# A change to a kernel

A Trainium2 kernel in raw Bass for eight cores. Each change is traced through the code before it is run; then its result is given, and at the end why.

## The inputs

From the reference program:

~~~python
kernel_name = 'mk_seq_preln_d1_jaxref_2048_a7bc33'
def setup_inputs(seed: int = 0):
    np.random.seed(seed)
    _w = jnp.asarray
    def _L0_attn_setup():
        import jax, jax.numpy as jnp
        import numpy as np
        import math
        B, T, D = (2, 2048, 2048)
        H, G, DQ, DV = (16, 4, 128, 128)
        REP = H // G
        ROPE_THETA = 10000.0
        def _rope(x):
            t = x.shape[2]
            inv_freq = 1.0 / ROPE_THETA ** (jnp.arange(0, DQ, 2, dtype=jnp.float32) / DQ)
            freqs = jnp.arange(t, dtype=jnp.float32)[:, None] * inv_freq[None, :]
            freqs = jnp.repeat(freqs, 2, axis=-1)
            cos, sin = (jnp.cos(freqs), jnp.sin(freqs))
            x2 = x.reshape(*x.shape[:-1], DQ // 2, 2)
            rot = jnp.stack([-x2[..., 1], x2[..., 0]], axis=-1).reshape(x.shape)
            return x * cos + rot * sin
        def _alibi(t):
            slopes = 2.0 ** (-jnp.arange(1, H + 1, dtype=jnp.float32) * 8.0 / H)
            pos = jnp.arange(t, dtype=jnp.float32)
            diff = jnp.abs(pos[:, None] - pos[None, :])
            return -diff[None, :, :] * slopes[:, None, None]
        key = jax.random.key(seed)
        ks = jax.random.split(key, 5)
        s = 0.02
        return {'hidden_states': jax.random.normal(ks[0], (B, T, D), jnp.float32), 'Wq': jax.random.normal(ks[1], (D, H * DQ), jnp.float32) * s, 'Wk': jax.random.normal(ks[2], (D, G * DQ), jnp.float32) * s, 'Wv': jax.random.normal(ks[3], (D, G * DV), jnp.float32) * s, 'Wo': jax.random.normal(ks[4], (H * DV, D), jnp.float32) * s, 'bo': jnp.zeros((D,), jnp.float32)}
    _L0_attn_in = _L0_attn_setup()
    def _L0_ffn_setup():
        import jax, jax.numpy as jnp
        import numpy as np
        GROUP_SIZE = 64
        def ternary_quant(w_fp32, g=GROUP_SIZE):
            w = w_fp32.astype(jnp.bfloat16)
            w_g = w.reshape(-1, g)
            scale = jnp.clip(jnp.mean(jnp.abs(w_g), axis=-1, keepdims=True), 1e-08, None)
            q = jnp.clip(jnp.round(w_g / scale), -1, 1)
            w_hat = (q * scale).reshape(w.shape)
            return w + jax.lax.stop_gradient(w_hat - w)
        def rms_norm(x):
            eps = jnp.finfo(x.dtype).eps.astype(jnp.float32)
            xf = x.astype(jnp.float32)
            inv = jax.lax.rsqrt(jnp.mean(xf * xf, axis=-1, keepdims=True) + eps)
            return (xf * inv).astype(x.dtype)
        key = jax.random.key(seed)
        k1, k2, k3 = jax.random.split(key, 3)
        B, S, D = (2, 2048, 2048)
        H = 4 * D
        x = jax.random.normal(k1, (B, S, D), dtype=jnp.float32).astype(jnp.bfloat16)
        w_gate_up = jax.random.normal(k2, (2 * H, D), dtype=jnp.float32) * 0.02
        w_proj = jax.random.normal(k3, (D, H), dtype=jnp.float32) * 0.02
        return {'x': x, 'w_gate_up': w_gate_up, 'w_proj': w_proj}
    _L0_ffn_in = _L0_ffn_setup()
    _d = {
        "L0_attn_hidden_states": _L0_attn_in["hidden_states"],
        "L0_attn_Wq": _L0_attn_in["Wq"],
        "L0_attn_Wk": _L0_attn_in["Wk"],
        "L0_attn_Wv": _L0_attn_in["Wv"],
        "L0_attn_Wo": _L0_attn_in["Wo"],
        "L0_attn_bo": _L0_attn_in["bo"],
        "L0_ffn_w_gate_up": _L0_ffn_in["w_gate_up"],
        "L0_ffn_w_proj": _L0_ffn_in["w_proj"],
    }
    _x0 = _d["L0_attn_hidden_states"]
    _d["L0_attn_hidden_states"] = jax.random.normal(jax.random.fold_in(jax.random.key(seed), 1), (2, 4096, 2048), dtype=_x0.dtype)
    del _x0
    return _d
~~~

## The kernel

This version passes the check below. Parts that the changes do not touch are left out, as marked.

~~~python
import numpy as np
import ml_dtypes
from contextlib import ExitStack
import concourse.bass as bass
import concourse.mybir as mybir
F32 = mybir.dt.float32
BF16 = mybir.dt.bfloat16
AF = mybir.ActivationFunctionType
ALU = mybir.AluOpType
AX = mybir.AxisListType
BF = ml_dtypes.bfloat16
SOFTCAP = 30.0
ROPE_THETA = 10000.0
LN_EPS = 1e-5
RMS_EPS = float(np.finfo(np.float32).eps)
SCALE_MIN = float(np.float32(BF(1e-8)))
T, D, H, G, HFF = 4096, 2048, 16, 4, 8192
DC = D // 128
NT, NCH = T // 128, T // 512
ORDER = (2, 0, 3, 4, 1, 5, 6, 7)
NSTEP = 144
NSLOT = 8
OWN = 128 * NSLOT
GW = G * 128
REP = H // G
# ... lines 26 to 28 left out
NBLK = NB1 + DC * 4
BASE = 16512
KB = 1024
CS = 1.0 / (SOFTCAP * float(np.sqrt(128.0)))
SLOPES = [float(np.float32(2.0) ** np.float32(-(h + 1) * 8.0 / H)) for h in range(H)]
def tiles_of(lane):
    return [lane + 4 * k for k in range(8)] + [t for t in range(NT) if t % 4 != lane]
def quad(b):
    return (b, 8 + 3 * b, 9 + 3 * b, 10 + 3 * b)
def wo_dc(n):
    return n if n < DC else 2 * DC - 1 - n
def wo_slot(n):
    return n % 6 if n < DC else (wo_slot(2 * DC - 1 - n) if n < DC + 6 else wo_slot(n - 6))
def wo_loaded(n):
    return n < DC or n >= DC + 6
def wo_count(n):
    return sum(1 for k in range(n + 1) if wo_loaded(k) and wo_slot(k) == wo_slot(n))
GROUPS = ([(blk, tc) for tc in range(2) for blk in range(4)]
          + [(blk, tc) for blk in range(4, NB1) for tc in range(2)])
def done(blk):
    if blk < 4:
        return 5 + blk
    return 2 * blk + 2 if blk < NB1 else 2 * NB1 + blk - NB1 + 1
def gate_count(blk, tc):
    return blk + 1 + tc if blk >= 4 else 2 * tc + blk // 2 + 1
def up_count(blk, tc):
    return blk + tc if blk >= 5 else 2 * tc + blk // 2 + 1
def chunk_items(ci, kinds):
    return [(kind, ci, i) for kind in kinds for i in range(4)]
ITEMS = (chunk_items(0, "TK") + chunk_items(1, "TK") + chunk_items(0, "V") + chunk_items(1, "V")
         + [("Q", 1, h) for h in range(H)] + chunk_items(2, "TKV") + chunk_items(3, "TKV")
         + chunk_items(4, "TKV") + [("Q", 4, h) for h in range(H)]
         + chunk_items(5, "TKV") + chunk_items(6, "TKV") + chunk_items(7, "TKV"))
NPRE = 28
NFRONT = 4
SHARE = [4, 4, 4, 12]
for n_items, n_steps in ((12, 7), (40, 28), (12, 20), (12, 24)):
    SHARE += [n_items * (i + 1) // n_steps - n_items * i // n_steps for i in range(n_steps)]
SHARE += [0] * (NSTEP - len(SHARE))
STEPS = [(k, g, b) for k in range(NSLOT) for g in range(G) for b in range(k + 1)]
WFIRST = 176
WBESIDE = 14
def wo_quarter(w):
    i = w - WFIRST
    return divmod(i // 2, 4) if i >= 0 and i % 2 == 0 and i // 2 < 4 * WBESIDE else None
def place(item):
    return ITEMS.index(item)
def ended(item):
    return sum(1 for it in ITEMS[:place(item) + 1] if it[0] != "T")
def roped(item):
    return sum(1 for it in ITEMS[:place(item)] if it[0] in "KQ")
def valued(item):
    return sum(1 for it in ITEMS[:place(item)] if it[0] == "V")
def queried(item):
    return sum(1 for it in ITEMS[:place(item)] if it[0] == "Q")
def first_bank(item):
    return sum(2 if it[0] == "T" else 1 for it in ITEMS[:place(item)])
BANK_USE = [(it, j) for it in ITEMS for j in range(2 if it[0] == "T" else 1)]
def step_items(n):
    first = NPRE + sum(SHARE[:n])
    return ITEMS[first:first + SHARE[n]]
def diagonals(w):
    return sum(1 for v in range(w + 1) if STEPS[v // 2][0] == STEPS[v // 2][2])
def half_items(w):
    items = step_items(w // 2)
    cut = (len(items) + 1) // 2
    return items[cut:] if w % 2 else items[:cut]
def last_rotation(ci):
    return ("Q", ci, H - 1) if ci in (1, 4) else ("K", ci, 3)
def bf16_parts(v):
    v = np.asarray(v, dtype=np.float32)
    hi = v.astype(BF)
    r = v - hi.astype(np.float32)
    mid = r.astype(BF)
    return [hi, mid, (r - mid.astype(np.float32)).astype(BF)]
def x_slot(n):
    return n % 4 if n < 8 else n % 2
def x_count(n):
    return sum(1 for m in range(n + 1) if x_slot(m) == x_slot(n))
def x_before(n):
    return max([m for m in range(n) if x_slot(m) == x_slot(n)], default=-1)
def host_inputs(ins):
# ... lines 111 to 115 left out
    wv = np.asarray(ins["Wv"], dtype=np.float32).reshape(DC, 128, GW)
    wvt = np.ascontiguousarray(wv.transpose(1, 0, 2)).reshape(128, DC * GW)
    wq = np.asarray(ins["Wq"], dtype=np.float32).reshape(DC, 128, H, 128)[:, :, :, split]
# ... lines 119 to 130 left out
    for r, part in enumerate(bf16_parts(slope)):
        biasq[:, r], biasq[:, 3 + r] = part[:, None], part[:, None]
    for r, part in enumerate(bf16_parts(-slope[:, None] * p[None, :].astype(np.float32))):
# ... lines 134 to 136 left out
    for c in range(8):
# ... lines 138 to 141 left out
        xs = x[b][order, :]
        ang = order.astype(np.float64)[None, :] * inv[:, None]
        cos_fm = np.concatenate([np.cos(ang), np.cos(ang)]).astype(np.float32)
        sin_fm = np.concatenate([np.sin(ang), -np.sin(ang)]).astype(np.float32)
        near = np.array([tiles[t] - tiles[0] for t in quad(0)])
        dist = (128 * near[None, :, None] + p[:, None, None] - p[None, None, :]).reshape(128, 512)
        biask = np.zeros((4, 32, 8, 128), dtype=BF)
        biask[:, 0:3] = (128 * near[:, None] - 512 * np.arange(8)[None, :]).astype(BF)[:, None, :, None]
        biask[:, 3:6] = p.astype(BF)
        biask[:, 6:9] = 1.0
        biask = biask.reshape(128, 1024)
        in_maps.append(dict(
            x_all=xs, wq=wqt, wk=wkt, wv=wvt,
            wo=wot, bo_fm=bo_fm, wt=wt,
            cos_fm=cos_fm, sin_fm=sin_fm,
            ident=np.eye(128, dtype=BF), ones_sq=np.ones((128, 128), dtype=BF),
            blk4=np.kron(np.eye(32, dtype=np.float32), np.ones((4, 4), dtype=np.float32)).astype(BF),
            x_ofm=np.ascontiguousarray(
                xs[:OWN, :].T.reshape(128, DC, OWN).transpose(1, 0, 2)).reshape(D, OWN),
            biask=biask, biasq=biasq, causal=(dist <= 0).astype(BF),
        ))
    return in_maps
def assemble(results):
    out = np.empty((2, T, D), dtype=np.float32)
    for c in range(8):
        b, lane = c // 4, c % 4
        qall = (np.array(tiles_of(lane)[:NSLOT])[:, None] * 128 + np.arange(128)[None, :]).reshape(-1)
        out[b, qall, :] = results[c]["out_fm"].reshape(DC, 128, OWN).transpose(2, 1, 0).reshape(OWN, D)
    return out
SEMS = ("const wk0 wk1 wk2 wk3 wv atab tab xt0 xt1 xt2 xt3 wq0 wq1 wq2 bns bna half vareps rstd lnout ltp levac proj rope vevac "
        "qk tanh expo mask pv cevac dcopy recip ctx "
        "wo0 wo1 wo2 wo3 wo4 wo5 xin0 xin1 xin2 xin3 womm wores x1copy x1sq x1stat s2small s2rs ln2 x1store "
        "raw0 raw1 raw2 raw3 wpart wtot wsc wabs wsgn wmask wmul wq grp gate up sq sqmm "
        "r2small r2ln r2rs x1ld0 x1ld1 oscale oadd out0 out1").split()
def unit_stats(u):
    if u < 8:
        return (2 * u, 2 * u + 1)
    return (2 * u - 2, 2 * u - 1) if u >= 9 else ()
class Prog:
    pass
def build():
    nc = bass.Bass("TRN2", target_bir_lowering=False)
    P = Prog()
    P.nc = nc
    top = ExitStack()
    EI, EO = "ExternalInput", "ExternalOutput"
    ap = {}
    for n_, sh, dt_, kd in [
        ("x_all", [T, D], F32, EI),
        ("wq", [H * 128, DC * 128], F32, EI), ("wk", [G * 128, D], F32, EI),
        ("wv", [128, DC * GW], F32, EI), ("wo", [H * 128, D], F32, EI),
        ("bo_fm", [128, DC], F32, EI),
        ("wt", [NBLK * 128, 2048], F32, EI), ("x_ofm", [D, OWN], F32, EI),
        ("cos_fm", [128, T], F32, EI), ("sin_fm", [128, T], F32, EI),
        ("ident", [128, 128], BF16, EI), ("ones_sq", [128, 128], BF16, EI), ("blk4", [128, 128], BF16, EI),
        ("biask", [128, 1024], BF16, EI), ("biasq", [128, H * 128], BF16, EI), ("causal", [128, 512], BF16, EI),
        ("out_fm", [D, OWN], F32, EO),
        ("x1s", [D, OWN], F32, "Internal"),
    ]:
        ap[n_] = nc.dram_tensor(n_, sh, dt_, kind=kd).ap()
    P.ap = ap
    P.s = {s: top.enter_context(nc.semaphore(s)) for s in SEMS}
    P.pq = top.enter_context(nc.psum_tensor("pq4", [128, 2048], F32))
    P.p4 = top.enter_context(nc.psum_tensor("pf4t", [128, 512], F32))
    P.p5 = top.enter_context(nc.psum_tensor("pf5t", [128, 512], F32))
    P.p6 = top.enter_context(nc.psum_tensor("pf6t", [128, 512], F32))
    P.p7 = top.enter_context(nc.psum_tensor("pf7t", [128, 512], F32))
    b = {}
    P.b = b
    def at(off, name, shape, dtype):
        b[name] = nc.alloc_sbuf_tensor_at(name, shape, dtype, offset=BASE + off)
        size = shape[1] * (4 if dtype == F32 else 2)
        end = off + (size + 31) // 32 * 32
        assert BASE + end <= 229344, name
        return end
# ... lines 217 to 238 left out
    for n_ in ("cos", "sin"):
# ... lines 240 to 258 left out
    for n_ in ("smm", "smv", "smr", "tmpw0"):
# ... lines 260 to 268 left out
    for i in (0, 1):
        o = at(o, f"wpart{i}", [128, 128], F32)
    for i in range(4):
        o = at(o, f"wsc{i}", [128, 128], BF16)
        o = at(o, f"wth{i}", [128, 128], BF16)
    for i in (0, 1):
        o = at(o, f"sq{i}", [128, OWN], BF16)
    o = at(o, "ln2x", [128, DC * OWN], BF16)
    for i in range(4):
        o = at(o, f"raw{i}", [128, 2048], BF16)
    for i in range(4):
        o = at(o, f"aw{i}", [128, 2048], BF16)
    o = at(o, "hn", [128, NH2 * OWN], BF16)
    o = at(9 * KB, "rbc", [128, OWN], F32)
    for i in (0, 1):
        o = at(o, f"x1l{i}", [128, OWN], F32)
        o = at(o, f"obuf{i}", [128, 512], F32)
    block = top.enter_context(nc.Block())
    block.tensor(lambda e: pe_program(e, P))
    block.scalar(lambda e: act_program(e, P))
    block.vector(lambda e: dve_program(e, P))
    block.gpsimd(lambda e: pool_program(e, P))
    block.sync(lambda e: sp_program(e, P))
    top.close()
    return nc
def pf(P, i, tw=512):
    if i < 4:
        return P.pq[:, i * 512: i * 512 + tw]
    return (P.p4, P.p5, P.p6, P.p7)[i - 4][:, 0:tw]
def own(P, name, dc, tc):
    return P.b[name][:, dc * OWN + tc * 512: dc * OWN + tc * 512 + 512]
def x1_tile(P, dc, tc):
    o = tc * 512 * DC + dc * 512
    return P.b["x1"][:, o:o + 512]
def key_tile(P, g, st):
    o = (st // 4) * 2048 + g * 512 + (st % 4) * 128
    return P.b["kfm"][:, o:o + 128]
def value_tile(P, st):
    o = (7 - st // 4) * 2048 + (st % 4) * 512
    return P.b["vtm"][:, o:o + 512]
def q_cols(P, k, g):
    o = k * 2048 + g * 512
    return P.b["qctx"][:, o:o + 512]
def ctx_half(P, hc, tc):
    return P.b["qctx"][:, tc * 8192:(tc + 1) * 8192].rearrange("p (k f) -> p k f", f=2048)[:, :, hc * 128:hc * 128 + 128]
def lnfm(P, ci):
    return P.b["lnfm1" if ci == 0 else "lnfm0"]
def probs(P, w, i):
    return P.b[f"pr{w % 4}"][:, i * 512:(i + 1) * 512]
def chunk(P, k, c):
    return P.b[f"aw{k % 4}"][:, c * 128:(c + 1) * 128]
def sum_bank(P, k):
    return pf(P, (6 if k < 4 else 4) + k % 2)
def pe_program(e, P):
    s, b, pq = P.s, P.b, P.pq
    ident, ones = b["ident_sb"], b["ones_sq_sb"]
    e.wait_ge(s["const"], 64)
    def wait_bank(u):
        if u >= 2:
            (kind, ci, i), j = BANK_USE[u - 2]
            if kind == "T":
                e.wait_ge(s["levac"], 2 * (4 * ci + i) + j + 1)
            elif kind == "V":
                e.wait_ge(s["vevac"], valued((kind, ci, i)) + 1)
            else:
                e.wait_ge(s["rope"], 4 * roped((kind, ci, i)) + 3)
    def project(item):
        kind, ci, i = item
        u = first_bank(item)
        ln = lnfm(P, ci)
        if kind == "T":
            n = 4 * ci + i
            e.wait_ge(s["lnout"], n + 1)
            for j in range(2):
                wait_bank(u + j)
                tp = pf(P, 6 + (u + j) % 2).bitcast(BF16)
                for c in range(8):
                    m = e.transpose(tp[:, c * 128:(c + 1) * 128],
                                    b[f"ln1tm{n % 2}"][:, (8 * j + c) * 128:(8 * j + c + 1) * 128], ident[:])
                m.then_inc(s["ltp"], 1)
            return
        bank = pf(P, 6 + u % 2)
        wait_bank(u)
        if kind == "Q":
            n = queried(item)
            e.wait_ge(s[f"wq{n % 3}"], 16 * (n // 3 + 1))
            for dc in range(DC):
                m = e.matmul(bank, b[f"wqh{n % 3}"][:, dc * 128:(dc + 1) * 128], ln[:, dc * 512:(dc + 1) * 512],
                             start=(dc == 0), stop=(dc == DC - 1))
        elif kind == "K":
            if i == 0:
                e.wait_ge(s["levac"], 8 * ci + 8)
            if ci == 0:
                e.wait_ge(s[f"wk{i}"], 16)
            for dc in range(DC):
                m = e.matmul(bank, b["wkb"][:, i * D + dc * 128: i * D + dc * 128 + 128],
                             ln[:, dc * 512:(dc + 1) * 512], start=(dc == 0), stop=(dc == DC - 1))
        else:
            if ci == 0 and i == 0:
                e.wait_ge(s["wv"], 16)
            for dc in range(DC):
                m = e.matmul(bank, ln[:, dc * 512 + i * 128: dc * 512 + i * 128 + 128],
                             b["wvb"][:, dc * GW:(dc + 1) * GW], start=(dc == 0), stop=(dc == DC - 1))
        m.then_inc(s["proj"], 1)
# ... lines 373 to 387 left out
    def scores(w):
# ... lines 389 to 394 left out
        for j in range(2):
            r = 32 * (2 * half + j)
            e.matmul(pf(P, 2 * half + j), b["biask_sb"][r:r + 32, (k - bq) * 128:(k - bq + 1) * 128],
                     b["biasq_sb"][r:r + 32, g * 512:(g + 1) * 512], start=True, stop=False)
        e.wait_ge(s["rope"], 4 * roped(("Q", 4 if k >= 4 else 1, 4 * g + 3)) + 4)
        last = max(ORDER.index(st // 4) for st in quad(bq))
        e.wait_ge(s["rope"], 4 * roped(("K", last, g)) + 4)
# ... lines 402 to 424 left out
    for item in ITEMS[:NPRE]:
# ... lines 426 to 445 left out
    e.wait_ge(s["ctx"], 32)
    def block_sum(k):
        e.wait_ge(s["wabs"], k + 1)
        if k == 4:
            e.wait_ge(s["s2small"], 6)
        if k >= 2:
            e.wait_ge(s["wsc"], 2 * (k - 2) + 1)
        for c in range(4):
            m = e.matmul(sum_bank(P, k), b["blk4_sb"][:], b[f"aw{k % 4}"][:, c * 512:(c + 1) * 512],
                         start=(c == 0), stop=(c == 3))
        m.then_inc(s["wtot"], 1)
    def ln2_stat(n):
        dc = n % DC
        e.wait_ge(s["x1copy"], n + 1)
        if n == DC:
            e.wait_ge(s["s2small"], 2)
        e.matmul(pf(P, 4), b["ones_sq_sb"][:], b[f"x1b{n % 2}"][:], start=(dc == 0), stop=(dc == DC - 1))
        e.wait_ge(s["x1sq"], n + 1)
        e.matmul(pf(P, 5), b["ones_sq_sb"][:], b[f"x1q{n % 2}"][:], start=(dc == 0), stop=(dc == DC - 1)
                 ).then_inc(s["x1stat"], 1)
    for n in range(DC, 2 * DC):
# ... lines 467 to 481 left out
    def square_sum(hc):
        e.wait_ge(s["sq"], hc + 1)
        if hc == 0:
            e.wait_ge(s["wsc"], 8)
        for tc in range(2):
            m = e.matmul(pf(P, 6 + tc), b["ones_sq_sb"][:], b[f"sq{hc % 2}"][:, tc * 512: tc * 512 + 512],
                         start=(hc == 0), stop=(hc == NH2 - 1))
        m.then_inc(s["sqmm"], 1)
    for g, (blk, tc) in enumerate(GROUPS):
        if tc == 0 or blk < 4:
            e.wait_ge(s["wq"], blk + 1)
        if g < 4:
            e.wait_ge(s["wores"], 29 + g)
        else:
            pb, pt = GROUPS[g - 4]
            if pb % 2:
                e.wait_ge(s["up"], up_count(pb, pt))
            else:
                e.wait_ge(s["gate"], gate_count(pb, pt))
        for c in range(DC):
            if g == 0 or g == 4:
                e.wait_ge(s["ln2"], 32 * tc + 2 * c + 2)
            m = e.matmul(pf(P, g % 4), chunk(P, blk, c), own(P, "ln2x", c, tc), start=(c == 0), stop=(c == DC - 1))
            if c == (12 if blk < 4 else 4) and tc == 1 and blk >= 1:
                block_sum(blk + 3)
            if c == 8:
                if g == 0:
                    ln2_stat(30)
                    ln2_stat(31)
                if blk >= 4 and blk % 2 == 0 and tc == 0:
                    square_sum(blk // 2 - 2)
        m.then_inc(s["grp"], 1)
    for k in range(NB1, NBLK):
        db, sb = divmod(k - NB1, 4)
        e.wait_ge(s["wq"], k + 1)
        if sb == 0:
            if db == 0:
                e.wait_ge(s["gate"], gate_count(NB1 - 2, 1))
            elif db == 1:
                e.wait_ge(s["up"], up_count(NB1 - 1, 1))
            else:
                e.wait_ge(s["oscale"], 2 * (db - 1))
        for c in range(16):
            hc = 16 * sb + c
            for tc in range(2):
                if db == 0 and c == 15:
                    e.wait_ge(s["up"], up_count(2 * hc + 1, tc))
                m = e.matmul(pf(P, 2 * (db % 2) + tc), chunk(P, k, c), own(P, "hn", hc, tc),
                             start=(hc == 0), stop=(hc == NH2 - 1))
            if c == 7 and k in (NB1, NB1 + 2):
                square_sum(k // 2 - 2)
            if c == 10 and k + 3 < NBLK:
                block_sum(k + 3)
        m.then_inc(s["grp"], 1)
def act_program(e, P):
    s, b = P.s, P.b
    def project(item):
        kind, ci, i = item
        u = first_bank(item)
        if kind == "T":
            n = 4 * ci + i
            if i == 0 and ci >= 2:
                e.wait_ge(s["proj"], ended(item))
            for j in range(2):
                e.wait_ge(s["ltp"], 2 * n + j + 1)
                e.copy(out=lnfm(P, ci)[:].rearrange("p (dc n) -> p dc n", n=512)
                       [:, 8 * j:8 * j + 8, i * 128:(i + 1) * 128],
                       in_=pf(P, 6 + (u + j) % 2).bitcast(BF16).rearrange("p (k n) -> p k n", n=128)
                       ).then_inc(s["levac"], 1)
        elif kind == "V":
            e.wait_ge(s["proj"], ended(item))
            e.activation(out=value_tile(P, 4 * ORDER[ci] + i), in_=pf(P, 6 + u % 2), func=AF.Copy
                         ).then_inc(s["vevac"], 1)
    def leave(n):
        k, g, bq = STEPS[n]
        e.wait_ge(s["pv"], 2 * n + 2)
        e.activation(out=q_cols(P, k, g), in_=P.p4[:], func=AF.Copy).then_inc(s["cevac"], 1)
        if n >= 1:
            e.wait_ge(s["ctx"], 4 * k + g)
        e.activation(out=b["dsb"][:], in_=P.p5[:], func=AF.Copy).then_inc(s["dcopy"], 1)
    for item in ITEMS[:NPRE]:
        project(item)
    def expo(w):
        e.wait_ge(s["tanh"], w + 1)
        if w >= 4:
            e.wait_ge(s["pv"], w - 3)
        e.activation(out=b[f"pr{w % 4}"][:], in_=b[f"u{w % 2}"][:], func=AF.Exp, scale=SOFTCAP).then_inc(s["expo"], 1)
# ... lines 569 to 593 left out
    def weight_parts(k):
        e.wait_ge(s[f"raw{k % 4}"], 16 * (k // 4 + 1))
        if k >= 4:
            e.wait_ge(s["grp"], done(k - 4))
        e.activation(out=b[f"aw{k % 4}"][:], in_=b[f"raw{k % 4}"][:], func=AF.Abs).then_inc(s["wabs"], 1)
        e.wait_ge(s["wabs"], k + 1)
        e.activation(out=b[f"raw{k % 4}"][:], in_=b[f"raw{k % 4}"][:], func=AF.Sign).then_inc(s["wsgn"], 1)
    def half_rstd(tc):
        e.wait_ge(s["s2small"], 4 * tc + 4)
        e.activation(out=b["smr"][:], in_=b["smv"][:], func=AF.Ln).then_inc(s["s2rs"], 1)
        e.wait_ge(s["s2rs"], 2 * tc + 1)
        e.activation(out=b["smr"][:], in_=b["smr"][:], func=AF.Exp, scale=-0.5).then_inc(s["s2rs"], 1)
    def square(hc):
        e.wait_ge(s["up"], up_count(2 * hc + 1, 1))
        if hc >= 2:
            e.wait_ge(s["sqmm"], hc - 1)
        e.activation(out=b[f"sq{hc % 2}"][:], in_=b["hn"][:, hc * OWN:(hc + 1) * OWN], func=AF.Square
                     ).then_inc(s["sq"], 1)
    def residual_parts(n):
        x1 = x1_tile(P, wo_dc(n), n // DC)
        e.wait_ge(s["wores"], n + 1)
        if n >= 2:
            e.wait_ge(s["x1stat"], n - 1)
        e.activation(out=b[f"x1b{n % 2}"][:], in_=x1, func=AF.Copy).then_inc(s["x1copy"], 1)
        e.activation(out=b[f"x1q{n % 2}"][:], in_=x1, func=AF.Square).then_inc(s["x1sq"], 1)
# ... lines 619 to 628 left out
    for g, (blk, tc) in enumerate(GROUPS):
        if blk % 2 == 0:
            hc = blk // 2
            e.wait_ge(s["grp"], g + 1)
            if hc == 12 and tc == 0:
                e.wait_ge(s["ln2"], 4 * DC)
                e.wait_ge(s["x1store"], 32 * DC)
            e.activation(out=own(P, "hn", hc, tc), in_=pf(P, g % 4), func=AF.Silu).then_inc(s["gate"], 1)
        if tc == 1:
            weight_parts(blk + 4)
            if blk % 2 == 0 and blk >= 2:
                square(blk // 2 - 1)
    for k in range(NB1, NBLK):
        if k == NB1 + 3:
            for tc in range(2):
# ... lines 644 to 647 left out
                e.activation(out=rb, in_=rb, func=AF.Exp, scale=-0.5).then_inc(s["r2rs"], 1)
        if k + 4 < NBLK:
            weight_parts(k + 4)
        if k == NB1:
            square(k // 2 - 1)
def dve_program(e, P):
    s, b = P.s, P.b
    def group_scales(k):
        e.wait_ge(s["wtot"], k + 1)
        e.reduce_sum(b[f"wpart{k % 2}"][:].unsqueeze(2), sum_bank(P, k).rearrange("p (c j) -> p j c", c=4), axis=AX.X
                     ).then_inc(s["wpart"], 1)
        e.wait_ge(s["wpart"], k + 1)
        e.tensor_scalar(b[f"wsc{k % 4}"][:], b[f"wpart{k % 2}"][:], 1.0 / 64, SCALE_MIN, ALU.mult, ALU.max
                        ).then_inc(s["wsc"], 1)
        e.wait_ge(s["wsc"], 2 * k + 1)
        e.tensor_scalar(b[f"wth{k % 4}"][:], b[f"wsc{k % 4}"][:], 0.5, None, ALU.mult).then_inc(s["wsc"], 1)
    def ternary(k):
        a3 = b[f"aw{k % 4}"][:].rearrange("p (c j) -> p c j", c=16)
        e.wait_ge(s["wsc"], 2 * k + 2)
        e.wait_ge(s["wabs"], k + 1)
        e.tensor_tensor(a3, a3, b[f"wth{k % 4}"][:].unsqueeze(1).broadcast_to([128, 16, 128]), ALU.is_gt
                        ).then_inc(s["wmask"], 1)
        e.wait_ge(s["wmask"], k + 1)
        e.tensor_tensor(a3, a3, b[f"wsc{k % 4}"][:].unsqueeze(1).broadcast_to([128, 16, 128]), ALU.mult
                        ).then_inc(s["wmul"], 1)
        e.wait_ge(s["wmul"], k + 1)
        e.wait_ge(s["wsgn"], k + 1)
        e.tensor_mul(b[f"aw{k % 4}"][:], b[f"aw{k % 4}"][:], b[f"raw{k % 4}"][:]).then_inc(s["wq"], 1)
    def x_stats(n):
        x, st, mv = b[f"xt{x_slot(n)}"], b[f"bst{n % 2}"], b[f"mv{n % 4}"]
        e.wait_ge(s[f"xt{x_slot(n)}"], 16 * x_count(n))
        if n >= 2:
            e.wait_ge(s["bna"], n - 1)
        if n >= 4:
            e.wait_ge(s["lnout"], n - 3)
        for c in range(4):
            e.bn_stats(st[:, 6 * c:6 * c + 6], x[:, 512 * c:512 * c + 512]).then_inc(s["bns"], 1)
        e.wait_ge(s["bns"], 4 * n + 4)
        e.bn_aggr(mv[:], st[:]).then_inc(s["bna"], 1)
    def x_normal(n):
        e.wait_ge(s["rstd"], n + 1)
        if n >= 2:
            e.wait_ge(s["ltp"], 2 * (n - 2) + 2)
        e.tensor_scalar(b[f"ln1tm{n % 2}"][:], b[f"xt{x_slot(n)}"][:], b[f"mv{n % 4}"][:, 0:1], b[f"rs{n % 4}"][:],
                        ALU.subtract, ALU.mult).then_inc(s["lnout"], 1)
    def project(item):
        kind, ci, i = item
        if kind == "T":
            n = 4 * ci + i
            if n + 2 < NT:
                x_normal(n + 2)
            if n + 3 < NT:
                x_stats(n + 3)
            return
        if kind == "V":
            return
        r = roped(item)
        c = ORDER[ci]
        cos, sin = b["cos"], b["sin"]
        ps = pf(P, 6 + first_bank(item) % 2)
        if kind == "K" and i == 0:
            e.wait_ge(s["tab"], 32 * (ci + 1))
        e.wait_ge(s["proj"], ended(item))
        if r:
            e.wait_ge(s["rope"], 4 * r)
        e.tensor_tensor(b["rt1"][:], ps, cos[:], ALU.mult).then_inc(s["rope"], 1)
        e.tensor_tensor(b["rt2"][0:64, :], ps[64:128, :], sin[64:128, :], ALU.mult).then_inc(s["rope"], 1)
        e.tensor_tensor(b["rt2"][64:128, :], ps[0:64, :], sin[0:64, :], ALU.mult).then_inc(s["rope"], 1)
        e.wait_ge(s["rope"], 4 * r + 3)
        if kind == "K":
            o = c * 2048 + i * 512
            e.tensor_tensor(b["kfm"][:, o:o + 512], b["rt1"][:], b["rt2"][:], ALU.add).then_inc(s["rope"], 1)
        else:
            q4 = (b["qctx"][:, c * 8192:(c + 1) * 8192].rearrange("p (k f) -> p k f", f=2048)
                  [:, :, i * 128:(i + 1) * 128])
            e.tensor_tensor(q4, b["rt1"][:].rearrange("p (k n) -> p k n", n=128),
                            b["rt2"][:].rearrange("p (k n) -> p k n", n=128), ALU.add).then_inc(s["rope"], 1)
    def masked(w):
        pr = b[f"pr{w % 4}"][:].rearrange("p (t h q) -> p t h q", t=2, h=4)
        ca = b["causal_sb"][:, w % 2 * 256: w % 2 * 256 + 256].rearrange("p (t q) -> p t q", t=2)
        e.wait_ge(s["expo"], w + 1)
        e.tensor_tensor(pr, pr, ca.unsqueeze(2).broadcast_to([128, 2, 4, 128]), ALU.mult).then_inc(s["mask"], 1)
    def divide(n):
        k, g, bq = STEPS[n]
        e.wait_ge(s["dcopy"], 4 * k + g + 1)
        e.reciprocal(b["dsb"][:], b["dsb"][:]).then_inc(s["recip"], 1)
        e.wait_ge(s["recip"], 4 * k + g + 1)
        e.tensor_tensor(q_cols(P, k, g), q_cols(P, k, g), b["dsb"][:], ALU.mult).then_inc(s["ctx"], 1)
    def residual(n):
        dc, tc = wo_dc(n), n // DC
        if n % 4 == 0:
            e.wait_ge(s[f"xin{dc // 4}"], 16 * (tc + 1))
        e.wait_ge(s["womm"], n + 1)
        x1 = x1_tile(P, dc, tc)
        bank = pf(P, n % 4) if tc else pf(P, 6 + (len(BANK_USE) + n) % 2)
        e.scalar_tensor_tensor(x1, bank, b["bo_fm_sb"][:, dc:dc + 1], x1, ALU.add, ALU.add).then_inc(s["wores"], 1)
    x_stats(0)
    x_normal(0)
    x_stats(1)
    x_normal(1)
    x_stats(2)
    for item in ITEMS[:NPRE]:
        project(item)
    e.wait_ge(s["atab"], 48)
    for n in range(NSTEP):
        k, g, bq = STEPS[n]
        if n < NFRONT:
            if n >= 2:
                divide(n - 2)
            for item in step_items(n):
                project(item)
        for w in (2 * n, 2 * n + 1):
            if n >= NFRONT:
                for item in half_items(w):
                    project(item)
            if bq == k:
                masked(w)
            if wo_quarter(w) and wo_quarter(w)[1] == 3:
                residual(wo_quarter(w)[0])
        if n >= NFRONT and STEPS[n - 1][2] == 0:
# ... lines 768 to 771 left out
    def half_moments(tc):
        k = 4 * tc
        e.wait_ge(s["x1stat"], DC * (tc + 1))
        if tc:
            e.wait_ge(s["ln2"], 2 * DC)
        e.tensor_scalar(b["smm"][:], pf(P, 4), 1.0 / D, None, ALU.mult).then_inc(s["s2small"], 1)
        e.tensor_scalar(b["smv"][:], pf(P, 5), 1.0 / D, LN_EPS, ALU.mult, ALU.add).then_inc(s["s2small"], 1)
        e.wait_ge(s["s2small"], k + 1)
        e.tensor_mul(b["smr"][:], b["smm"][:], b["smm"][:]).then_inc(s["s2small"], 1)
        e.wait_ge(s["s2small"], k + 3)
        e.tensor_sub(b["smv"][:], b["smv"][:], b["smr"][:]).then_inc(s["s2small"], 1)
    def normalize(tc, dc):
        i = DC * tc + dc
        e.wait_ge(s["s2rs"], 2 * tc + 2)
        if i >= 2:
            e.wait_ge(s["ln2"], 2 * i - 2)
        e.tensor_tensor(b[f"tmpw{i % 2}"][:], x1_tile(P, dc, tc), b["smm"][:], ALU.subtract).then_inc(s["ln2"], 1)
        e.wait_ge(s["ln2"], 2 * i + 1)
        e.tensor_tensor(own(P, "ln2x", dc, tc), b[f"tmpw{i % 2}"][:], b["smr"][:], ALU.mult).then_inc(s["ln2"], 1)
    for u in range(DC):
        residual(DC + u)
# ... lines 793 to 804 left out
    for dc in range(DC):
        normalize(1, dc)
    def gated(blk, tc):
        h = own(P, "hn", blk // 2, tc)
        g = GROUPS.index((blk, tc))
        e.wait_ge(s["grp"], g + 1)
        e.wait_ge(s["gate"], gate_count(blk - 1, tc))
        e.tensor_mul(h, h, pf(P, g % 4)).then_inc(s["up"], 1)
    gated(1, 0)
    gated(3, 0)
    gated(1, 1)
    for k in range(4, NBLK + 4):
        if k < NBLK:
            group_scales(k)
            ternary(k)
        if k == 5:
            gated(3, 1)
        if 8 <= k < NB1 + 3 and k % 2 == 0:
            gated(k - 3, 0)
            gated(k - 3, 1)
        if k == NB1 + 5:
            e.wait_ge(s["sqmm"], NH2)
            e.wait_ge(s["grp"], done(NB1 - 1))
            for tc in range(2):
                e.tensor_scalar(b["rbc"][:, tc * 512: tc * 512 + 512], pf(P, 6 + tc), 1.0 / HFF, RMS_EPS,
                                ALU.mult, ALU.add).then_inc(s["r2small"], 1)
        if k >= NB1 + 6 and (k - NB1 - 6) % 4 == 0:
            db = (k - NB1 - 6) // 4
            for tc in range(2):
                n = 2 * db + tc
                ob = b[f"obuf{n % 2}"]
                e.wait_ge(s["grp"], done(NB1 + 4 * db + 3))
                e.wait_ge(s["r2rs"], tc + 1)
                if n >= 2:
                    e.wait_ge(s[f"out{n % 2}"], 16 * (n // 2))
                e.tensor_tensor(ob[:], pf(P, 2 * (db % 2) + tc), b["rbc"][:, tc * 512: tc * 512 + 512], ALU.mult
                                ).then_inc(s["oscale"], 1)
                e.wait_ge(s[f"x1ld{db % 2}"], 16 * (db // 2 + 1))
                e.wait_ge(s["oscale"], n + 1)
                e.tensor_add(ob[:], ob[:], b[f"x1l{db % 2}"][:, tc * 512: tc * 512 + 512]).then_inc(s["oadd"], 1)
def pool_program(e, P):
    s, b, ap = P.s, P.b, P.ap
    def load_wq(n):
        h = n % H
        if n >= 3:
            e.wait_ge(s["proj"], ended([it for it in ITEMS if it[0] == "Q"][n - 3]))
        e.dma_start(out=b[f"wqh{n % 3}"][:], in_=ap["wq"][h * 128:(h + 1) * 128, :]).then_inc(s[f"wq{n % 3}"], 16)
    def x_rstd(n):
        e.wait_ge(s["bna"], n + 1)
        if n >= 4:
            e.wait_ge(s["lnout"], n - 3)
        e.tensor_scalar(b[f"rs{n % 4}"][:], b[f"mv{n % 4}"][:, 1:2], LN_EPS, None, ALU.add).then_inc(s["vareps"], 1)
        e.wait_ge(s["vareps"], n + 1)
        e.tensor_tensor(b[f"rs{n % 4}"][:], b[f"rs{n % 4}"][:], b["mhalf"][:], ALU.pow).then_inc(s["rstd"], 1)
    e.memset(b["mhalf"][:], -0.5).then_inc(s["half"], 1)
    e.wait_ge(s["half"], 1)
    def load_wk(g):
        e.dma_start(out=b["wkb"][:, g * D:(g + 1) * D], in_=ap["wk"][g * 128:(g + 1) * 128, :]
                    ).then_inc(s[f"wk{g}"], 16)
    x_rstd(0)
    x_rstd(1)
    load_wk(0)
    load_wk(1)
    x_rstd(2)
    load_wk(2)
    load_wk(3)
    for item in ITEMS:
        kind, ci, i = item
        if kind == "T" and 4 * ci + i + 3 < NT:
            x_rstd(4 * ci + i + 3)
            if ci == 0 and i == 1:
                e.dma_start(out=b["wvb"][:], in_=ap["wv"]).then_inc(s["wv"], 16)
            if ci == 0 and i >= 1:
                load_wq(i - 1)
        if kind == "Q" and 1 <= queried(item) < 2 * H - 2:
            load_wq(queried(item) + 2)
    def load_wo(n):
        if n >= 6:
            e.wait_ge(s["womm"], n - 5)
        dc = wo_dc(n)
        e.dma_start(out=b[f"wob{wo_slot(n)}"][:], in_=ap["wo"][dc * 128:(dc + 1) * 128, :]
                    ).then_inc(s[f"wo{wo_slot(n)}"], 16)
    def load_block(k):
        if k >= 4:
            e.wait_ge(s["wq"], k - 3)
        e.dma_start(out=b[f"raw{k % 4}"][:], in_=ap["wt"][k * 128:(k + 1) * 128, :]).then_inc(s[f"raw{k % 4}"], 16)
    e.wait_ge(s["proj"], ended(ITEMS[-1]))
    for n in range(DC):
        load_wo(n)
    e.wait_ge(s["ctx"], 32)
    for k in range(3):
        load_block(k)
    for n in range(DC + 6, 2 * DC):
        load_wo(n)
        if n == DC + 6:
            load_block(3)
        if n in (24, 26, 29, 31):
            load_block({24: 4, 26: 5, 29: 6, 31: 7}[n])
    for k in range(8, NBLK):
        load_block(k)
def sp_program(e, P):
    s, b, ap = P.s, P.b, P.ap
    def load_x(n):
        if x_before(n) >= 0:
            e.wait_ge(s["lnout"], x_before(n) + 1)
        o = 512 * ORDER[n // 4] + 128 * (n % 4)
        e.dma_start(out=b[f"xt{x_slot(n)}"][:], in_=ap["x_all"][o:o + 128, :]).then_inc(s[f"xt{x_slot(n)}"], 16)
    def load_tables(ci):
        c = ORDER[ci]
        if ci:
            e.wait_ge(s["rope"], 4 * roped(last_rotation(ci - 1)) + 4)
        for n_ in ("cos", "sin"):
            e.dma_start(out=b[n_][:], in_=ap[n_ + "_fm"][:, c * 512:(c + 1) * 512]).then_inc(s["tab"], 16)
    for n in range(4):
        load_x(n)
    for src, dst in [("ident", "ident_sb"), ("blk4", "blk4_sb"), ("ones_sq", "ones_sq_sb"), ("bo_fm", "bo_fm_sb")]:
        e.dma_start(out=b[dst][:], in_=ap[src]).then_inc(s["const"], 16)
    load_tables(0)
    e.wait_ge(s["wk2"], 16)
    for n in range(4, 8):
        load_x(n)
    for src in ("biask", "biasq", "causal"):
        e.dma_start(out=b[src + "_sb"][:], in_=ap[src]).then_inc(s["atab"], 16)
    load_tables(1)
    for n in range(8, NT):
        load_x(n)
        if n % 4 == 3:
            load_tables(n // 4)
    def store_out(db, tc):
        n = 2 * db + tc
        e.wait_ge(s["oadd"], n + 1)
        e.dma_start(out=ap["out_fm"][db * 128:(db + 1) * 128, tc * 512: tc * 512 + 512], in_=b[f"obuf{n % 2}"][:]
                    ).then_inc(s[f"out{n % 2}"], 16)
    def load_residual(i, tc):
        o = tc * 512 * DC + i * 2048
        e.dma_start(out=b["x1"][:, o:o + 2048].rearrange("p (dc n) -> p dc n", n=512),
                    in_=ap["x_ofm"][512 * i:512 * i + 512, tc * 512:tc * 512 + 512].rearrange("(dc p) n -> p dc n", p=128)
                    ).then_inc(s[f"xin{i}"], 16)
    def store_residual(n):
        dc, tc = wo_dc(n), n // DC
        e.wait_ge(s["wores"], n + 1)
        e.dma_start(out=ap["x1s"][dc * 128:(dc + 1) * 128, tc * 512: tc * 512 + 512], in_=x1_tile(P, dc, tc)
                    ).then_inc(s["x1store"], 16)
    e.wait_ge(s["proj"], ended(ITEMS[-1]))
    for i in range(4):
        load_residual(i, 0)
    for n in range(WBESIDE - 1):
        store_residual(n)
    e.wait_ge(s["ctx"], 32)
    for i in (3, 2, 1, 0):
        load_residual(i, 1)
    for n in range(WBESIDE - 1, 2 * DC):
        store_residual(n)
    e.wait_ge(s["x1store"], 32 * DC)
    e.wait_ge(s["grp"], done(NB1 - 1))
    for db in range(DC):
        if db >= 2:
            e.wait_ge(s["oadd"], 2 * (db - 1))
        e.dma_start(out=b[f"x1l{db % 2}"][:], in_=ap["x1s"][db * 128:(db + 1) * 128, :]
                    ).then_inc(s[f"x1ld{db % 2}"], 16)
        if db >= 1:
            for tc in range(2):
                store_out(db - 1, tc)
# ... lines 968 to 986 left out
    res = run_bass_kernel_spmd(nc, in_maps, core_ids=list(range(8)))
    return assemble(res.results)
~~~

## The check

Each version is built for the chip and then run in the instruction-level simulator with its race detector on. The run must end, and the outputs must be finite and agree with the reference within bounds. A version can fail by a data race, a semaphore race, a deadlock, NaN or inf, wrong values, a read of memory that it has not written, or a refusal by the build. The simulator fills memory that was never written with NaN and refuses most reads of bytes that still belong to an earlier tile.

## Change 1, to the kernel above

~~~diff
--- before.py
+++ after.py
@@ -55,13 +55,13 @@
     return blk + tc if blk >= 5 else 2 * tc + blk // 2 + 1
 def chunk_items(ci, kinds):
     return [(kind, ci, i) for kind in kinds for i in range(4)]
-ITEMS = (chunk_items(0, "TK") + chunk_items(1, "TK") + chunk_items(0, "V") + chunk_items(1, "V")
+ITEMS = (chunk_items(0, "TKV") + chunk_items(1, "TKV")
          + [("Q", 1, h) for h in range(H)] + chunk_items(2, "TKV") + chunk_items(3, "TKV")
          + chunk_items(4, "TKV") + [("Q", 4, h) for h in range(H)]
          + chunk_items(5, "TKV") + chunk_items(6, "TKV") + chunk_items(7, "TKV"))
-NPRE = 28
+NPRE = 32
 NFRONT = 4
-SHARE = [4, 4, 4, 12]
+SHARE = [4, 4, 6, 6]
 for n_items, n_steps in ((12, 7), (40, 28), (12, 20), (12, 24)):
     SHARE += [n_items * (i + 1) // n_steps - n_items * i // n_steps for i in range(n_steps)]
 SHARE += [0] * (NSTEP - len(SHARE))
@@ -156,6 +156,8 @@
             cos_fm=cos_fm, sin_fm=sin_fm,
             ident=np.eye(128, dtype=BF), ones_sq=np.ones((128, 128), dtype=BF),
             blk4=np.kron(np.eye(32, dtype=np.float32), np.ones((4, 4), dtype=np.float32)).astype(BF),
+            blk32=np.kron(np.eye(32, dtype=np.float32), np.ones((4, 1), dtype=np.float32)).astype(BF),
+            spread=np.tile(np.kron(np.eye(32, dtype=np.float32), np.ones((1, 4), dtype=np.float32)), (4, 1)).astype(BF),
             x_ofm=np.ascontiguousarray(
                 xs[:OWN, :].T.reshape(128, DC, OWN).transpose(1, 0, 2)).reshape(D, OWN),
             biask=biask, biasq=biasq, causal=(dist <= 0).astype(BF),
@@ -171,7 +173,7 @@
 SEMS = ("const wk0 wk1 wk2 wk3 wv atab tab xt0 xt1 xt2 xt3 wq0 wq1 wq2 bns bna half vareps rstd lnout ltp levac proj rope vevac "
         "qk tanh expo mask pv cevac dcopy recip ctx "
         "wo0 wo1 wo2 wo3 wo4 wo5 xin0 xin1 xin2 xin3 womm wores x1copy x1sq x1stat s2small s2rs ln2 x1store "
-        "raw0 raw1 raw2 raw3 wpart wtot wsc wabs wsgn wmask wmul wq grp gate up sq sqmm "
+        "raw0 raw1 raw2 raw3 sumc wsl wsplit wpart wtot wsc wabs wsgn wmask wmul wq grp gate up sq sqmm "
         "r2small r2ln r2rs x1ld0 x1ld1 oscale oadd out0 out1").split()
 def unit_stats(u):
     if u < 8:
@@ -194,6 +196,7 @@
         ("wt", [NBLK * 128, 2048], F32, EI), ("x_ofm", [D, OWN], F32, EI),
         ("cos_fm", [128, T], F32, EI), ("sin_fm", [128, T], F32, EI),
         ("ident", [128, 128], BF16, EI), ("ones_sq", [128, 128], BF16, EI), ("blk4", [128, 128], BF16, EI),
+        ("blk32", [128, 32], BF16, EI), ("spread", [128, 128], BF16, EI),
         ("biask", [128, 1024], BF16, EI), ("biasq", [128, H * 128], BF16, EI), ("causal", [128, 512], BF16, EI),
         ("out_fm", [D, OWN], F32, EO),
         ("x1s", [D, OWN], F32, "Internal"),
@@ -279,6 +282,11 @@
     for i in range(4):
         o = at(o, f"aw{i}", [128, 2048], BF16)
     o = at(o, "hn", [128, NH2 * OWN], BF16)
+    for i in (0, 1):
+        o = at(o, f"wsp{i}", [128, 384], BF16)
+    o = at(o, "wres", [128, 128], F32)
+    o = at(o, "blk32_sb", [128, 32], BF16)
+    o = at(o, "spread_sb", [128, 128], BF16)
     o = at(9 * KB, "rbc", [128, OWN], F32)
     for i in (0, 1):
         o = at(o, f"x1l{i}", [128, OWN], F32)
@@ -454,6 +462,27 @@
             m = e.matmul(sum_bank(P, k), b["blk4_sb"][:], b[f"aw{k % 4}"][:, c * 512:(c + 1) * 512],
                          start=(c == 0), stop=(c == 3))
         m.then_inc(s["wtot"], 1)
+    def slice_sum(k):
+        e.wait_ge(s["wabs"], k + 1)
+        if k == 4:
+            e.wait_ge(s["s2small"], 6)
+            e.wait_ge(s["sumc"], 32)
+        else:
+            e.wait_ge(s["wpart"], k)
+        for i in range(4):
+            m = e.matmul(P.p4[32 * i:32 * i + 32, :], b["blk32_sb"][:], b[f"aw{k % 4}"][:, i * 512:(i + 1) * 512],
+                         start=True, stop=True)
+        m.then_inc(s["wsl"], 1)
+    def spread_sum(k):
+        e.wait_ge(s["wsplit"], 4 * (k - 4) + 4)
+        if k == 4:
+            e.wait_ge(s["s2small"], 6)
+        if k >= 5:
+            e.wait_ge(s["wsc"], 2 * (k - 1) + 1)
+        for c in range(3):
+            m = e.matmul(P.p5[:, k % 2 * 128:k % 2 * 128 + 128], b["spread_sb"][:], b[f"wsp{k % 2}"][:, c * 128:(c + 1) * 128],
+                         start=(c == 0), stop=(c == 2))
+        m.then_inc(s["wtot"], 1)
     def ln2_stat(n):
         dc = n % DC
         e.wait_ge(s["x1copy"], n + 1)
@@ -502,8 +531,11 @@
             if g == 0 or g == 4:
                 e.wait_ge(s["ln2"], 32 * tc + 2 * c + 2)
             m = e.matmul(pf(P, g % 4), chunk(P, blk, c), own(P, "ln2x", c, tc), start=(c == 0), stop=(c == DC - 1))
-            if c == (12 if blk < 4 else 4) and tc == 1 and blk >= 1:
-                block_sum(blk + 3)
+            if tc == 1:
+                if c == (6 if blk >= 4 else 13) and blk >= 2:
+                    spread_sum(blk + 2)
+                if c == (1 if blk >= 4 else 11) and blk >= 1:
+                    slice_sum(blk + 3)
             if c == 8:
                 if g == 0:
                     ln2_stat(30)
@@ -530,8 +562,10 @@
                              start=(hc == 0), stop=(hc == NH2 - 1))
             if c == 7 and k in (NB1, NB1 + 2):
                 square_sum(k // 2 - 2)
-            if c == 10 and k + 3 < NBLK:
-                block_sum(k + 3)
+            if c == 8 and k + 3 < NBLK:
+                slice_sum(k + 3)
+            if c == 11 and k + 2 < NBLK:
+                spread_sum(k + 2)
         m.then_inc(s["grp"], 1)
 def act_program(e, P):
     s, b = P.s, P.b
@@ -654,13 +688,23 @@
     s, b = P.s, P.b
     def group_scales(k):
         e.wait_ge(s["wtot"], k + 1)
-        e.reduce_sum(b[f"wpart{k % 2}"][:].unsqueeze(2), sum_bank(P, k).rearrange("p (c j) -> p j c", c=4), axis=AX.X
-                     ).then_inc(s["wpart"], 1)
-        e.wait_ge(s["wpart"], k + 1)
-        e.tensor_scalar(b[f"wsc{k % 4}"][:], b[f"wpart{k % 2}"][:], 1.0 / 64, SCALE_MIN, ALU.mult, ALU.max
+        if k < 4:
+            total = b[f"wpart{k % 2}"][:]
+            e.reduce_sum(total.unsqueeze(2), sum_bank(P, k).rearrange("p (c j) -> p j c", c=4), axis=AX.X
+                         ).then_inc(s["wpart"], 1)
+            e.wait_ge(s["wpart"], k + 1)
+        else:
+            total = P.p5[:, k % 2 * 128:k % 2 * 128 + 128]
+        e.tensor_scalar(b[f"wsc{k % 4}"][:], total, 1.0 / 64, SCALE_MIN, ALU.mult, ALU.max
                         ).then_inc(s["wsc"], 1)
         e.wait_ge(s["wsc"], 2 * k + 1)
         e.tensor_scalar(b[f"wth{k % 4}"][:], b[f"wsc{k % 4}"][:], 0.5, None, ALU.mult).then_inc(s["wsc"], 1)
+    def quarter_sums(k):
+        e.wait_ge(s["wsl"], k - 3)
+        if k >= 6:
+            e.wait_ge(s["wsplit"], 4 * (k - 6) + 4)
+        e.reduce_sum(b[f"wpart{k % 2}"][:].unsqueeze(2), P.p4[:].rearrange("p (c j) -> p j c", c=4), axis=AX.X
+                     ).then_inc(s["wpart"], 1)
     def ternary(k):
         a3 = b[f"aw{k % 4}"][:].rearrange("p (c j) -> p c j", c=16)
         e.wait_ge(s["wsc"], 2 * k + 2)
@@ -694,6 +738,8 @@
         kind, ci, i = item
         if kind == "T":
             n = 4 * ci + i
+            if n == 8:
+                x_stats(10)
             if n + 2 < NT:
                 x_normal(n + 2)
             if n + 3 < NT:
@@ -741,13 +787,20 @@
         x1 = x1_tile(P, dc, tc)
         bank = pf(P, n % 4) if tc else pf(P, 6 + (len(BANK_USE) + n) % 2)
         e.scalar_tensor_tensor(x1, bank, b["bo_fm_sb"][:, dc:dc + 1], x1, ALU.add, ALU.add).then_inc(s["wores"], 1)
-    x_stats(0)
-    x_normal(0)
-    x_stats(1)
-    x_normal(1)
-    x_stats(2)
+    for ci in range(2):
+        x_stats(4 * ci)
+        for n in range(4 * ci + 1, 4 * ci + 4):
+            x_stats(n)
+            x_normal(n - 1)
+        x_normal(4 * ci + 3)
+        for i in range(4):
+            project(("K", ci, i))
+    for n in (8, 9):
+        x_stats(n)
+        x_normal(n)
     for item in ITEMS[:NPRE]:
-        project(item)
+        if item[0] == "Q":
+            project(item)
     e.wait_ge(s["atab"], 48)
     for n in range(NSTEP):
         k, g, bq = STEPS[n]
@@ -813,15 +866,18 @@
     gated(1, 0)
     gated(3, 0)
     gated(1, 1)
+    quarter_sums(4)
     for k in range(4, NBLK + 4):
-        if k < NBLK:
-            group_scales(k)
-            ternary(k)
-        if k == 5:
+        if k == 6:
             gated(3, 1)
         if 8 <= k < NB1 + 3 and k % 2 == 0:
             gated(k - 3, 0)
             gated(k - 3, 1)
+        if k + 1 < NBLK:
+            quarter_sums(k + 1)
+        if k < NBLK:
+            group_scales(k)
+            ternary(k)
         if k == NB1 + 5:
             e.wait_ge(s["sqmm"], NH2)
             e.wait_ge(s["grp"], done(NB1 - 1))
@@ -862,20 +918,28 @@
         e.dma_start(out=b["wkb"][:, g * D:(g + 1) * D], in_=ap["wk"][g * 128:(g + 1) * 128, :]
                     ).then_inc(s[f"wk{g}"], 16)
     x_rstd(0)
-    x_rstd(1)
     load_wk(0)
     load_wk(1)
-    x_rstd(2)
+    x_rstd(1)
     load_wk(2)
     load_wk(3)
+    x_rstd(2)
+    e.dma_start(out=b["wvb"][:], in_=ap["wv"]).then_inc(s["wv"], 16)
+    for n in range(3, 6):
+        x_rstd(n)
+    load_wq(0)
+    x_rstd(6)
+    load_wq(1)
+    x_rstd(7)
+    load_wq(2)
+    x_rstd(8)
+    x_rstd(9)
     for item in ITEMS:
         kind, ci, i = item
-        if kind == "T" and 4 * ci + i + 3 < NT:
+        if kind == "T" and 8 <= 4 * ci + i < NT - 3:
+            if 4 * ci + i == 8:
+                x_rstd(10)
             x_rstd(4 * ci + i + 3)
-            if ci == 0 and i == 1:
-                e.dma_start(out=b["wvb"][:], in_=ap["wv"]).then_inc(s["wv"], 16)
-            if ci == 0 and i >= 1:
-                load_wq(i - 1)
         if kind == "Q" and 1 <= queried(item) < 2 * H - 2:
             load_wq(queried(item) + 2)
     def load_wo(n):
@@ -900,8 +964,27 @@
             load_block(3)
         if n in (24, 26, 29, 31):
             load_block({24: 4, 26: 5, 29: 6, 31: 7}[n])
-    for k in range(8, NBLK):
-        load_block(k)
+    def split_sums(k):
+        n = 4 * (k - 4)
+        part, res, sp = b[f"wpart{k % 2}"], b["wres"], b[f"wsp{k % 2}"]
+        e.wait_ge(s["wpart"], k + 1)
+        if n:
+            e.wait_ge(s["wsplit"], n)
+        if k >= 6:
+            e.wait_ge(s["wtot"], k - 1)
+        e.tensor_scalar(sp[:, 0:128], part[:], 1.0, None, ALU.mult).then_inc(s["wsplit"], 1)
+        e.wait_ge(s["wsplit"], n + 1)
+        e.tensor_tensor(res[:], part[:], sp[:, 0:128], ALU.subtract).then_inc(s["wsplit"], 1)
+        e.wait_ge(s["wsplit"], n + 2)
+        e.tensor_scalar(sp[:, 128:256], res[:], 1.0, None, ALU.mult).then_inc(s["wsplit"], 1)
+        e.wait_ge(s["wsplit"], n + 3)
+        e.tensor_tensor(sp[:, 256:384], res[:], sp[:, 128:256], ALU.subtract).then_inc(s["wsplit"], 1)
+    split_sums(4)
+    split_sums(5)
+    for k in range(8, NBLK + 2):
+        if k < NBLK:
+            load_block(k)
+        split_sums(k - 2)
 def sp_program(e, P):
     s, b, ap = P.s, P.b, P.ap
     def load_x(n):
@@ -920,7 +1003,7 @@
     for src, dst in [("ident", "ident_sb"), ("blk4", "blk4_sb"), ("ones_sq", "ones_sq_sb"), ("bo_fm", "bo_fm_sb")]:
         e.dma_start(out=b[dst][:], in_=ap[src]).then_inc(s["const"], 16)
     load_tables(0)
-    e.wait_ge(s["wk2"], 16)
+    e.wait_ge(s["wv"], 16)
     for n in range(4, 8):
         load_x(n)
     for src in ("biask", "biasq", "causal"):
@@ -955,6 +1038,9 @@
         load_residual(i, 1)
     for n in range(WBESIDE - 1, 2 * DC):
         store_residual(n)
+    e.wait_ge(s["ln2"], 4 * DC)
+    for n_ in ("blk32", "spread"):
+        e.dma_start(out=b[n_ + "_sb"][:], in_=ap[n_]).then_inc(s["sumc"], 16)
     e.wait_ge(s["x1store"], 32 * DC)
     e.wait_ge(s["grp"], done(NB1 - 1))
     for db in range(DC):
~~~

### Trace

1. The hunks in order:
   - `ITEMS` moves V of chunk 0 before T of chunk 1; `NPRE` 28 to 32; `SHARE` head 4,4,6,6.
   - Host and DRAM inputs `blk32` [128,32] and `spread` [128,128]; semaphores `sumc wsl wsplit`.
   - SBUF after `hn`: `wsp0/1`, `wres`, `blk32_sb`, `spread_sb`.
   - PE: `slice_sum` into `P.p4`, `spread_sum` into halves of `P.p5`, replacing `block_sum` for blocks 4 and up.
   - DVE: `group_scales` reads p5; new `quarter_sums`; the prologue is reordered; `x_stats(10)` moves; `gated(3, 1)` goes to k == 6.
   - Pool: prologue reordered; `split_sums` interleaved with `load_block`.
   - SP: waits `wv` instead of `wk2`; loads the two constants after `ln2` 64.

2. Do the item counts still agree? T0 K0 V0 T1 K1 V1 is 24 items, so 32 includes Q heads 0–7. Steps 0 and 1 take heads 8–15, steps 2 and 3 take the 12 items of chunk 2. 32+20 = 52 = 28+24, so the later shares keep their positions. Step n of the first four needs head 4n+3, which is never later than before. `valued`, `roped`, `ended` and `first_bank` are recomputed from `ITEMS`.

3. DVE prologue: stats 0, 1, normal 0, stats 2, normal 1, stats 3, normal 2, 3, then K0. Pool gives `x_rstd(0..3)` in that order; `x_rstd(3)` needs `bna` 4. Normal 3 needs `ltp` 4, from T item 1 of chunk 0. K0 on PE needs `levac` 8 and the `wk` loads, which Pool issued early. Then `x_stats(4)` needs `load_x(4)`; SP waits `wv` 16, and Pool issues that load after `x_rstd(2)`. No cycle. `load_tables(1)` waits `rope` 16, supplied by K0 on DVE before K1's wait of `tab` 64.

4. Are stats and normals each made once? The loop covers 0–7, then 8 and 9. T item 8 calls `x_stats(10)`, `x_normal(10)`, `x_stats(11)`; Pool's item loop adds `x_rstd(10)` before 11. At T item 8 Pool has passed `load_wq(17)`, which waits Q head 14, projected in step 1. DVE reaches normal 10 in step 2, so it does not hold that up. Reuse of `mv` and `rs` is held by `lnout, n - 3`. `x_stats(8)` needs `load_x(8)`, which waits `lnout` 5, done.

5. V0 is now evacuated before x tiles 4–7 are consumed. Its source `lnfm1` is complete (`levac` 8 was waited by K0) and T of chunk 1 writes `lnfm0`. Could `value_tile` overlap `xt2/xt3`? Their addresses are in left-out lines, so this stays undecided. The hidden front-step bodies of PE and ACT also cannot be read here.

6. Space: `rbc` starts at 9 KiB = 9216 and waits for `done(NB1 - 1)`. If `ln2x` starts there, `hn` (64 blocks of 2048 B, if NH2 = 64) ends at 9216+32768+16384+16384+131072 = 205824. Additions are 1536+512+64+256 = 2368, giving 208192, against 229344−16512 = 212832. It fits under that reading.

7. Do the new tail buffers still hold live older data? `slice_sum(4)` waits `sumc` 32, whose loads SP issues after `ln2` 64; `split_sums(4)` follows through `wpart` 5. So everything read by normalization is dead. Pending `x1store` reads of `x1` are not covered by that wait. `hn` waits for them at hc 12, offset 99328 under the same reading. `x1` is 65536 B; if it begins there it ends at 164864, well below 205824. The actual address is left out.

8. Arithmetic: `slice_sum` puts sums over 4 partitions of slice i at partitions 32i+m. `quarter_sums` adds 4 chunks. `spread[32i+m, q]` is 1 for q//4 == m, so the four slices are added and broadcast: 4·4·4 = 64 terms, as with `blk4`. Three bf16 parts preserve the fp32 value closely. The shapes are [128,32] against [128,512] into 32 partitions at 0/32/64/96; the Trainium skill's tensor-engine page allows those output starts as column tiles. Each matmul is its own start/stop group in its own quadrant. Pool touches SBUF only.

9. p4: last prior readers are `half_moments(1)`, closed by `s2small` 6. `slice_sum(k)` waits `wpart` k, meaning `quarter_sums(k-1)` has read p4. p5: `spread_sum(5)` waits `wsc` 9, the first operation of `group_scales(4)`. Thus no PE write meets a DVE read in that bank, though the halves share it.

10. SBUF reuse: `quarter_sums(6)` waits `wsplit` 4, after the last read of `wpart0` by block 4. `split_sums(6)` waits `wtot` 5, after `spread_sum(4)`. `wres` reuse waits `wsplit` n. Each dependent Pool operation waits for its predecessor. `ternary(k)` overwrites `aw` only after `wsc` 2k+2, downstream of the slice matmuls.

11. Deadlock, first trips. PE (1,1) at c=11 does slice 4, needing `wabs` 5; ACT makes it after group (0,1). DVE then does quarter 4 after `gated(1, 1)`. PE (2,1): slice 5 at c=11, spread 4 at c=13; DVE k=4 takes quarter 5, scales 4, ternary 4. PE (3,1): slice 6, spread 5. `gated(3, 1)` at k=6 precedes quarter 7, whose slice 7 sits in (4,1); PE there needs `up` 3 and `wq` 5, both earlier. Slice 8 in (5,1) needs `wabs` 9, made before ACT's `square(1)`.

12. Pool places `load_block(8)`, waiting `wq` 5, before split 6. Spread 6 runs in block 4, which already waited `wq` 5. In general spread blk+2 needs `load_block(blk+4)`, waiting `wq` blk+1, the wait at the top of that block. At DVE k=8, `gated(5, 1)` needs (5,1) finished, which needs split 7 and scales 6, both earlier.

13. Middle and last: at even k, slice k+1 and spread k are both in group (k−2,1), after `gated(k-3)`. With NB1 = 128, the final group issues slice 130 and spread 129; down block 128 issues slice 131 and spread 130. The guards `k + 3 < NBLK` and `k + 2 < NBLK` end both series at the last block. Pool's range to `NBLK + 2` splits up to NBLK−1, and DVE's `k + 1 < NBLK` matches.

14. Every printed handoff closes. The riskiest new access is `slice_sum` writing p4 while DVE may still reduce it; `e.wait_ge(s["wpart"], k)` closes it. What remains is SBUF overlap in the left-out layout, for the early V0 evacuation and the tail buffers. The forecast is a pass, with that reservation.

Verdict before the run: it passes the check (chance of passing: 73 in 100).

### Result

The version passed the check.

## Why change 1 passed

A near version failed with a data race:

~~~text
PsumBankConflict: PSUM bank conflict (core 0): PE WRITE(pf5t) and the earlier DVE READ(pf5t) both use PSUM bank 5, partitions 0-31, and nothing orders them: the earlier instruction is DVE instruction #710 and engine PE is only synchronized with DVE instructions through #709.
Prior Instruction I-20869 : DVE TensorScalarPtr out=[dt.bfloat16@wsc0_106_set:[[128, 128], [1, 128]]] in=[dt.float32@pf5t_set:[[512, 128], [1, 128]], 0.015625, 0.000000010011717677116394] op0=AluOpType.mult reverse0=False op1=AluOpType.max reverse1=False apply_transpose=False is_tensor_scalar_addr=False is_scalar_tensor_tensor=False is_tensor_tensor_scan=False negate_second_output=False  update:S[wsc]++1
[cut]
~~~

From that version to this one:

~~~diff
--- before.py
+++ after.py
@@ -478,6 +478,6 @@
         if k == 4:
             e.wait_ge(s["s2small"], 6)
-        if k >= 6:
-            e.wait_ge(s["wsc"], 2 * (k - 2) + 1)
+        if k >= 5:
+            e.wait_ge(s["wsc"], 2 * (k - 1) + 1)
         for c in range(3):
             m = e.matmul(P.p5[:, k % 2 * 128:k % 2 * 128 + 128], b["spread_sb"][:], b[f"wsp{k % 2}"][:, c * 128:(c + 1) * 128],
~~~

The place most easily broken is `P.p5`. `spread_sum(k)` writes `k % 2 * 128` to `+128`, while `group_scales(k-1)` reads the other 128-column slice. The columns differ, but the bank is the same. The PSUM page of the Trainium skill states that two engines on one bank and quadrant at the same time collide whatever the address, and the message applies the same bank rule.

The line that keeps it right is `e.wait_ge(s["wsc"], 2 * (k - 1) + 1)` under `if k >= 5:`. Each block adds two to `wsc`, so for k=5 the value is 9: blocks 0 to 3 give 8, and the first `tensor_scalar` of `group_scales(4)`, which reads p5, gives the ninth.

The near version waited only from k=6, and for `2 * (k - 2) + 1`, which covers the earlier user of the same slice and not the neighbouring one. Its message names a DVE read of pf5t writing `wsc0`, #710, with PE ordered only through #709. The `wsc0` output and the read from column 0 put it in a block divisible by 4, the first being `group_scales(4)`, against `spread_sum(5)`: DVE runs `quarter_sums(5)` just before it, and PE learns of that through `wpart` and `wsplit`. The part of the message printed here stops before the PE instruction. The near version on a chip: not run.

The trace in hindsight. The forecast was right. Step 9 decided it: `wsc` 9 for `spread_sum(5)`.

Step 5 is false in "V0 is now evacuated before x tiles 4–7 are consumed". `x_normal(4)` and `x_normal(5)` wait for `ltp` 6 and 8, both supplied by T of chunk 0. `x_stats(4)` to `x_stats(7)` need nothing from V0. The first such wait is `x_normal(6)`, for `ltp` 10.

Step 1's "halves of `P.p5`" is false: each slice is 128 of 512 columns, a quarter. Step 9 repeats the word in "the halves share it"; its ordering argument is true.

Steps 5, 6 and 7 rested on the left-out layout, and step 13 on an assumed `NB1 = 128`. The pass settles for the simulator the doubts about overlap and the front steps.

To carry over. When PE fills one column slice of a PSUM bank while VectorE reads another, check that PE's wait covers the latest read anywhere in that bank, and not only the last read of the slice being rewritten.
